# A change to a kernel

A Trainium2 kernel in raw Bass for eight cores. Each change is traced through the code before it is run; then its result is given, and at the end why.

## The inputs

From the reference program:

~~~python
kernel_name = 'mk_hybrid_d1_jaxref_1024_8b525a'
~~~

The reference program's inputs, by name, type and shape, before any split over the cores:

~~~text
L0_attn_a_x: float32 [8, 2048, 1024]
L0_attn_a_w_q: float32 [1024, 1024]
L0_attn_a_w_k: float32 [1024, 1024]
L0_attn_a_w_v: float32 [1024, 1024]
L0_attn_a_w_o: float32 [1024, 1024]
L0_attn_b_Wq: float32 [1024, 1024]
L0_attn_b_Wk: float32 [1024, 1024]
L0_attn_b_Wv: float32 [1024, 1024]
L0_attn_b_Wo: float32 [1024, 1024]
L0_ffn_router_w: float32 [16, 1024]
L0_ffn_correction_bias: float32 [16]
L0_ffn_gate_w: float32 [16, 1024, 256]
L0_ffn_up_w: float32 [16, 1024, 256]
L0_ffn_down_w: float32 [16, 256, 1024]
L0_ffn_shared_gate_w: float32 [2048, 1024]
L0_ffn_shared_up_w: float32 [2048, 1024]
L0_ffn_shared_down_w: float32 [1024, 2048]
~~~

## The kernel

This version passes the check below. Parts that the changes do not touch are left out, as marked.

~~~python
import numpy as np
import ml_dtypes
import concourse.bass as bass
import concourse.mybir as mybir
from concourse.bass_utils import run_bass_kernel_spmd
F32 = mybir.dt.float32
BF16 = mybir.dt.bfloat16
I32 = mybir.dt.int32
AF = mybir.ActivationFunctionType
ALU = mybir.AluOpType
AX = mybir.AxisListType
BF = ml_dtypes.bfloat16
S = 2048
H = 1024
NT = 16
CC = 8
NH = 16
DH = 64
QC = 512
NE = 16
WINDOW = 256
NBLK = 80
NSEQ = 4
SEQ = NBLK // NSEQ
LEAD = 44
SKIP = 4096.0
MAGIC = 12582912.0
ATTN_QK = ("aq", "ak", "bq", "bk")
ATTN_VO = ("av", "ao", "bv", "bo")
def _blocked(wt):
    c, f = wt.shape
    return np.ascontiguousarray(
        wt.reshape(c // 128, 128, f // 128, 128).transpose(2, 1, 0, 3)).reshape(f // 128, 128, c)
def host_prep(ins):
# ... lines 35 to 71 left out
        for kt, lo, hi in segs:
# ... lines 73 to 75 left out
    cf = np.zeros((128, 280), np.float32)
# ... lines 77 to 79 left out
    cf[:, 257] = -0.5
    cf[:, 258:274] = f32["L0_ffn_correction_bias"][None, :]
    cf[:, 274] = 1e-5
    d["cf"] = cf
    cb = np.zeros((128, 416), BF)
    cb[:, 0:128] = np.eye(128).astype(BF)
    cb[0:64, 128] = 1.0
# ... lines 87 to 91 left out
def group_steps(a, qc):
    if a:
        far = [("ones" if kt > 4 * qc else "full", [(kt, 0, QC)]) for kt in range(NT) if not 4 * qc <= kt < 4 * qc + 4]
        diag = [("diag", [(4 * qc + r, 0, QC)]) for r in range(4)]
        return far[:6] + diag + far[6:]
    out = []
    for j, segs in enumerate((((-2, 0, 128), (1, 128, 512)), ((-1, 0, 256), (2, 256, 512)), ((0, 0, 384), (3, 384, 512)))):
        out.append((j, [(4 * qc + kt, lo, hi) for kt, lo, hi in segs if 4 * qc + kt >= 0]))
    return out if qc else [out[2], out[0], out[1]]
def attn_steps(a):
    out = []
    for p in range(CC):
        for qc in range(4):
            g = group_steps(a, qc)
            for j, (kind, segs) in enumerate(g):
                out.append((p, qc, j, j == 0, j == len(g) - 1, kind, segs))
    return out
def attn_walk(a, ahead, steps):
    per = 64 if a else 12
    for p in range(ahead):
        for u in range(8):
            yield "mm", (p, u, 0, 8)
            for i in range(3):
                yield "rope", (p, u, i)
        if p == 0:
            for i in range(5):
                yield "chain", (p, i)
    pending = []
    total = len(steps)
    for n in range(total + 2):
# ... lines 122 to 125 left out
            yield "mask", n - 1
        if n >= 2:
            yield "values", n - 2
            for _ in range(1 if a else 2):
                if pending:
                    yield pending.pop(0)
            if steps[n - 2][4]:
                g = 4 * steps[n - 2][0] + steps[n - 2][1]
                yield "copyout", g
                pending += [("recip", (g, i)) for i in range(4)] + [("finish", g)]
        if p + ahead < CC and n < total:
            if a and k < 48:
                u, r = k // 6, k % 6
# ... lines 139 to 141 left out
                u, r = (k - 6) // 6, (k - 6) % 6
                if r % 2 == 0:
                    yield "rope", (p + 1, u, r // 2)
        if p + 1 < CC and n < total:
            if a and k >= 54 and k % 2 == 0:
                yield "chain", (p + 1, (k - 54) // 2)
            if not a and k < 5:
                yield "chain", (p + 1, k)
        if not a and p + ahead < CC and n < total:
            lo, hi = 64 * k // 12, 64 * (k + 1) // 12
            for m in range(lo, hi):
                yield "mm", (p + ahead, m // 8, m % 8, m % 8 + 1)
                if m % 8 == 7:
                    for i in range(3):
                        yield "rope", (p + ahead, m // 8, i)
    for ev in pending:
        yield ev
def build_nc():
    nc = bass.Bass("TRN2", target_bir_lowering=False)
    ap = {}
    def din(name, shape, dtype=F32):
        ap[name] = nc.dram_tensor(name, list(shape), dtype, kind="ExternalInput").ap()
# ... lines 164 to 175 left out
    yout = nc.dram_tensor("y", [S, H], F32, kind="ExternalOutput").ap()
    def scratch(name, shape, dtype):
        return nc.dram_tensor(name, list(shape), dtype, kind="Internal").ap()
# ... lines 179 to 181 left out
    wbf = scratch("wbf", (NE * 128, 6144), BF16)
    cf = nc.alloc_sbuf_tensor("cf_sb", [128, 280], F32)
    cb = nc.alloc_sbuf_tensor("cb_sb", [128, 416], BF16)
    identf, iota, pcol, neghalf = cf[:, 0:128], cf[:, 128:256], cf[:, 256:257], cf[:, 257:258]
    cbias, epsc = cf[:, 258:274], cf[:, 274:275]
    identb, sel32, maska, ltri = cb[:, 0:128], cb[:, 128:160], cb[:, 160:288], cb[:, 288:416]
    ones = nc.alloc_sbuf_tensor("ones", [128, 128], BF16)
    neg16 = nc.alloc_sbuf_tensor("neg16", [2, 128], F32)
    rw = nc.alloc_sbuf_tensor("rw_sb", [128, 128], BF16)
    w4 = nc.alloc_sbuf_tensor("w4", [128, 64], F32)
    slot_i = nc.alloc_sbuf_tensor("slot_i", [128, 64], I32)
    tok_i = nc.alloc_sbuf_tensor("tok_i", [128, NBLK], I32)
    wrow_i = nc.alloc_sbuf_tensor("wrow_i", [128, NBLK], I32)
    stats = nc.alloc_sbuf_tensor("stats", [128, 12], F32)
    mv = nc.alloc_sbuf_tensor("mv", [128, 4], F32)
    rstd = nc.alloc_sbuf_tensor("rstd", [128, 4], F32)
    nmax = nc.alloc_sbuf_tensor("nmax", [128, 2], F32)
    nred = nc.alloc_sbuf_tensor("nred", [2, 1], F32)
    bias = nc.alloc_sbuf_tensor("bias", [128, 2], F32)
    base = (nc.sbuf_base + 63) // 64 * 64
    assert base + 202 * 1024 <= nc.sbuf_top, (base, nc.sbuf_top)
    def at(name, shape, dtype, kb):
        return nc.alloc_sbuf_tensor_at(name, list(shape), dtype, offset=base + int(kb * 1024))
    XT = at("XT", (128, CC * S), BF16, 0)
    V = at("V", (128, NT * H), BF16, 32)
    WVO = at("WVO", (128, CC * H), BF16, 64)
    xt = [at(f"xt{i}", (128, H), F32, 80 + 4 * i) for i in range(3)]
    xn = [at(f"xn{i}", (128, H), BF16, 92 + 2 * i) for i in range(2)]
    AO = at("AO", (128, CC * S), BF16, 170)
    E = [at(f"E{i}", (128, 1024), BF16, 96 + 2 * i) for i in range(4)]
# ... lines 212 to 216 left out
    Q = [at(f"Q{i}", (128, S), BF16, 122 + 8 * i) for i in range(3)]
    K = [at(f"K{i}", (128, S), BF16, 126 + 8 * i) for i in range(3)]
    rp1 = at("rp1", (128, QC), F32, 146)
    rp2 = at("rp2", (128, QC), F32, 148)
    sq = at("sq", (128, 2 * S), BF16, 154)
    den = at("den", (128, QC), F32, 162)
    num = at("num", (128, QC), F32, 164)
    rcp = at("rcp", (128, QC), F32, 166)
    SL = [at(f"SL{i}", (128, 6144), BF16, 32 + 12 * i) for i in range(NSEQ)]
    XG = [at(f"XG{i}", (128, H), BF16, 80 + 2 * i) for i in range(3)]
    XGT = [at(f"XGT{i}", (128, H), BF16, 86 + 2 * i) for i in range(2)]
# ... lines 228 to 230 left out
    Y = [at(f"Y{i}", (128, H), BF16, 92 + 2 * i) for i in range(2)]
    SGU = [at(f"SGU{i}", (128, 2048), BF16, 96 + 4 * i) for i in range(2)]
    ssil = [at(f"ssil{i}", (128, QC), BF16, 104 + i) for i in range(2)]
    G = [at(f"G{i}", (128, H), BF16, 96 + 2 * i) for i in range(5)]
    G16 = [at(f"G16_{i}", (128, H), BF16, 32 + 2 * i) for i in range(16)]
    HH = at("HH", (128, NT * 2048), BF16, 106)
    SD = at("SDW", (128, 16 * H), BF16, 170)
    rt = {n: at(f"rt_{n}", (128, 256), F32, 32 + i) for i, n in enumerate(
        ("sc", "sb", "msk", "cnt", "ctm", "w", "pre", "cna", "cnb", "slot", "eq"))}
    rg = {n: at(f"rg_{n}", (128, 64), F32, 43 + 0.25 * i) for i, n in enumerate(
        ("gs", "gct", "gtm", "gm", "s1", "s2", "s3", "blk", "row", "sl4", "ta"))}
    re_ = {n: at(f"re_{n}", (128, 16), F32, 46 + 0.0625 * i) for i, n in enumerate(
        ("wsum", "nb", "ca", "cb", "tot"))}
    top8 = at("top8", (128, NT * 8), F32, 47)
    mskb = at("mskb", (128, 256), BF16, 47.5)
    ebl = at("ebl", (128, NBLK * 16), F32, 48)
    eb = at("eb", (128, NBLK), F32, 53)
    eq80 = at("eq80", (128, NBLK), F32, 53.5)
    rowhot = [at(f"rowhot{i}", (128, 512), BF16, 54 + i) for i in range(2)]
    blkeq = at("blkeq", (128, 4 * NBLK), BF16, 56)
    marks = [at(f"marks{i}", (128, 4 * 160), BF16, 57 + 1.25 * i) for i in range(2)]
    tokf = at("tokf", (128, NBLK), F32, 60)
    PP = [nc.alloc_psum_tensor(f"PP{i}", [128, 1024], F32) for i in range(4)]
    P = [PP[i // 2][:, (i % 2) * QC:(i % 2 + 1) * QC] for i in range(8)]
    PB = [PP[i // 2].bitcast(BF16)[:, (i % 2) * 1024:(i % 2 + 1) * 1024] for i in range(8)]
    def sems(*names):
        return {n: nc.alloc_semaphore(n) for n in names}
    ts = sems("const", "fill", "wvo", "rwl", "xl0", "xl1", "xl2", "xs0", "xs1", "xs2", "ad", "cm", "st", "mvs", "eps",
              "rs", "xns", "xd0", "xd1", "tr", "te", "vp", "va", "vd", "lg", "pr", "g0", "g1", "g2", "g3", "g4", *[f"g{i}" for i in range(5, 16)], "cast")
    ATT = ("w0", "w1", "cs", "u", "ra", "ue", "rb", "qk", "sqs", "cn", "cr", "ct", "cx", "cbm", "bia",
           "sc", "ex", "mk", "pv", "ev", "rc", "ao")
    FFN = ("gs0", "gs1", "sdl", "gate", "up", "si", "mu", "sig", "self", "msk", "pfx", "hot", "mark", "tok",
# ... lines 263 to 265 left out
        def __init__(self, a):
            self.a = a
            self.k = 0 if a else 1
            self.ahead = 1 if a else 2
            self.s = sems(*[("a_" if a else "b_") + n for n in ATT])
            self.s = {n[2:]: v for n, v in self.s.items()}
            self.steps = attn_steps(a)
            self.n = len(self.steps)
            self.wq, self.wk = ("aq", "ak") if a else ("bq", "bk")
            self.wo = "ao" if a else "bo"
            self.te0 = 0 if a else 32
        def walk(self):
            return attn_walk(self.a, self.ahead, self.steps)
    TA, TB = Attn(True), Attn(False)
    fs = sems(*["f_" + n for n in FFN])
    fs = {n[2:]: v for n, v in fs.items()}
    TOTAL = dict(gs0=128, gs1=128, sdl=256, gate=64, up=64, si=64, mu=64, sig=1, self=0, msk=1, pfx=1, hot=0,
                 mark=16, tok=3, xg0=27 * 16, xg1=27 * 16, xg2=26 * 16, ws0=320, ws1=320, ws2=320, ws3=320,
                 xt=80, xe=80, gu=80, sl=80, hm=80, ht=80, he=80, bd=80, ya=80, yb=80, ys0=640, ys1=640)
    def row_slot(q):
        if q < 64:
            return G[q % 5], ts[f"g{q % 5}"], 16 * (q // 5 + 1)
        k = (q - 64) % 16
        return G16[k], ts[f"g{k}"], 16 * ((q - 64) // 16 + 1 + len([m for m in range(64) if m % 5 == k]))
    def stored(n):
        return len([m for m in range(16, n + 1) if m % 3 == n % 3])
# ... lines 292 to 296 left out
        def load(t):
            n = 16 * ph + t
            k = n % 3
            if n >= 3:
                if n - 3 >= 16:
                    e.wait_ge(ts[f"xs{k}"], 16 * stored(n - 3))
                if n - 3 < 64:
                    e.wait_ge(ts["xns"], n - 2)
            if ph >= 2:
                e.wait_ge(ts[f"xs{(n - 16) % 3}"], 16 * stored(n - 16))
            src = xres[ph - 1] if ph else xres[0]
            e.dma_start(out=xt[k][:], in_=src[t * 128:(t + 1) * 128, :]).then_inc(ts[f"xl{k}"], 16)
# ... lines 309 to 324 left out
    def tensor_tiles(e, ph):
        if ph == 0:
            e.wait_ge(ts["const"], 32)
        if ph in (1, 3):
            T = (TA, TB)[ph // 2]
# ... lines 330 to 429 left out
    def scalar_tiles(e, ph):
        for t in range(NT + 4):
            n = 16 * ph + t
            if ph in (0, 2) and t >= 4:
                vt = 16 * (ph // 2) + t - 4
                e.wait_ge(ts["vp"], 2 * vt + 1)
                e.copy(V[:, (t - 4) * H:(t - 4) * H + QC], P[6]).then_inc(ts["va"], 1)
            if 2 <= t < NT + 2:
                m = n - 2
                e.wait_ge(ts["tr"], m + 1)
                dst = XT[:].rearrange("p (c s) -> p c s", c=CC)[:, :, (t - 2) * 128:(t - 1) * 128]
                e.copy(dst, PB[4].rearrange("p (c s) -> p c s", c=CC)).then_inc(ts["te"], 1)
    def gpsimd_rstd(e, n):
        e.wait_ge(ts["mvs"], n + 1)
        if n >= 2:
            e.wait_ge(ts["xns"], n - 1)
        r = rstd[:, n % 2:n % 2 + 1]
        e.tensor_tensor(r, mv[:, 2 * (n % 2) + 1:2 * (n % 2) + 2], epsc, ALU.add).then_inc(ts["eps"], 1)
        e.wait_ge(ts["eps"], n + 1)
        e.tensor_tensor(r, r, neghalf, ALU.pow).then_inc(ts["rs"], 1)
    def tensor_attn(e, T):
# ... lines 451 to 453 left out
        def fill(bank, sem, count):
            e.wait_ge(*read_by[bank])
            read_by[bank] = (sem, count)
        for ev, d in T.walk():
            if ev == "mm":
# ... lines 459 to 462 left out
                if lo == 0:
                    e.wait_ge(ts["te"], T.te0 + 4 * qc + 4)
                    if u == 0:
                        e.wait_ge(s[f"w{p % 2}"], 32 * (p // 2 + 1))
# ... lines 467 to 474 left out
                    mm.then_inc(s["u"], 1)
            elif ev == "chain":
                p, i = d
                if i == 0:
                    e.wait_ge(s["sqs"], 8 * p + 8)
                    if p == 0:
                        e.wait_ge(ts["const"], 32)
                        e.wait_ge(ts["fill"], 2)
                    for z in range(2):
                        fill(6 + z, s["cr"], 2 * p + z + 1)
                        for j in range(4):
                            mm = e.matmul(P[6 + z][32 * j:32 * j + 32, :], sel32,
                                          sq[:, z * S + j * QC:z * S + j * QC + QC],
                                          start=True, stop=True, tile_position=(0, 32 * j))
                        mm.then_inc(s["cn"], 1)
                elif i == 2:
                    e.wait_ge(s["cr"], 2 * p + 2)
                    fill(6, s["cx"], p + 1)
                    e.transpose(P[6][0:2, 0:128], nmax[:], identf).then_inc(s["ct"], 1)
                elif i == 4:
                    e.wait_ge(s["cx"], p + 1)
                    fill(7, s["bia"], p + 1)
                    e.matmul(P[7][:, 0:1], neg16[:], nred[:], start=True, stop=True).then_inc(s["cbm"], 1)
            elif ev == "scores":
                n = d
                p, qc, j, first, last, kind, segs = T.steps[n]
                b = 2 * (n % 2)
                if first and qc == 0:
                    e.wait_ge(s["qk"] if a else s["ue"], 8 * (p + 1))
                if n >= 2:
                    e.wait_ge(s["ex"], n - 1)
# ... lines 506 to 557 left out
    def scalar_attn(e, T):
        s, a = T.s, T.a
        for ev, d in T.walk():
            if ev == "scores":
                n = d
                p, qc, j, first, last, kind, segs = T.steps[n]
                if first and qc == 0:
                    e.wait_ge(s["bia"], p + 1)
                e.wait_ge(s["sc"], n + 1)
                if n >= 4:
                    e.wait_ge(s["pv"], n - 3)
                lo = segs[0][1]
                e.activation(E[n % 4][:].rearrange("p (h q) -> p h q", h=2)[:, :, lo:QC],
                             PP[n % 2][:].rearrange("p (h q) -> p h q", h=2)[:, :, lo:QC], AF.Exp,
                             bias=bias[:, p % 2:p % 2 + 1], scale=0.125).then_inc(s["ex"], 1)
            elif ev == "rope" and not a and d[2] == 0:
                p, u, i = d
                n = 8 * p + u
                e.wait_ge(s["u"], n + 1)
                dst = (Q, K)[u % 2][p % 3][:, (u // 2) * QC:(u // 2 + 1) * QC]
                e.copy(dst, P[6 + n % 2]).then_inc(s["ue"], 1)
            elif ev == "copyout" and not a:
                g = d
                e.wait_ge(s["pv"], 12 * (g // 4) + 3 * (g % 4) + 3)
                if g:
                    e.wait_ge(s["ao"], g)
                e.copy(den[:], P[5]).then_inc(s["ev"], 1)
                e.copy(num[:], P[4]).then_inc(s["ev"], 1)
    def vector_attn(e, T):
        s, a = T.s, T.a
        masks = 0
        cut = []
        e.wait_ge(s["cs"], 32 if a else 16)
        for ev, d in T.walk():
            if ev == "rope":
# ... lines 593 to 597 left out
                if i == 0 and a:
                    e.wait_ge(s["u"], n + 1)
                    if n:
                        e.wait_ge(s["qk"], n)
                    e.tensor_mul(rp1[:], pb, csc[:, qc * QC:(qc + 1) * QC]).then_inc(s["ra"], 1)
                    e.stream_shuffle(rp2[:], pb, [(z + 16) % 32 for z in range(32)]).then_inc(s["ue"], 1)
                elif i == 1 and a:
                    e.wait_ge(s["ue"], n + 1)
                    e.tensor_mul(rp2[:], rp2[:], css[:, qc * QC:(qc + 1) * QC]).then_inc(s["rb"], 1)
                    e.wait_ge(s["ra"], n + 1)
                    e.wait_ge(s["rb"], n + 1)
                    e.tensor_add(dst, rp1[:], rp2[:]).then_inc(s["qk"], 1)
                elif i == 2:
                    if a:
                        e.wait_ge(s["qk"], n + 1)
                    else:
                        e.wait_ge(s["ue"], n + 1)
                    if u == 0 and p:
                        e.wait_ge(s["cn"], 2 * p)
                    e.tensor_mul(sq[:, (u % 2) * S + qc * QC:(u % 2) * S + (qc + 1) * QC], dst, dst).then_inc(s["sqs"], 1)
            elif ev == "chain":
                p, i = d
                if i == 1:
                    for z in range(2):
                        e.wait_ge(s["cn"], 2 * p + z + 1)
                        if p:
                            e.wait_ge(s["ct"], p)
                        e.tensor_reduce(nmax[:, z:z + 1], P[6 + z], AX.X, ALU.max).then_inc(s["cr"], 1)
                elif i == 3:
                    e.wait_ge(s["ct"], p + 1)
                    e.tensor_reduce(nred[:], P[6][0:2, 0:128], AX.X, ALU.max).then_inc(s["cx"], 1)
                elif i == 4:
                    e.wait_ge(s["cbm"], p + 1)
                    if p >= 2:
                        e.wait_ge(s["ex"], (64 if a else 12) * (p - 1))
                    e.tensor_copy(bias[:, p % 2:p % 2 + 1], P[7][:, 0:1]).then_inc(s["bia"], 1)
            elif ev == "mask":
                n = d
                p, qc, j, first, last, kind, segs = T.steps[n]
# ... lines 637 to 655 left out
            elif ev == "copyout" and a:
                g = d
                e.wait_ge(s["pv"], 16 * (g + 1))
                if g:
                    e.wait_ge(s["ao"], g)
                e.tensor_copy(den[:], P[5]).then_inc(s["ev"], 1)
                e.tensor_copy(num[:], P[4]).then_inc(s["ev"], 1)
            elif ev == "recip":
                g, i = d
                e.wait_ge(s["ev"], 2 * g + 2)
                if g:
                    e.wait_ge(s["ao"], g)
                e.reciprocal(rcp[:, i * 128:i * 128 + 128], den[:, i * 128:i * 128 + 128]).then_inc(s["rc"], 1)
            elif ev == "finish":
                g = d
                e.wait_ge(s["rc"], 4 * g + 4)
                o = AO[:, (g // 4) * S + (g % 4) * QC:(g // 4) * S + (g % 4 + 1) * QC]
                e.tensor_mul(o, num[:], rcp[:]).then_inc(s["ao"], 1)
    def tensor_ffn(e, f):
        s = fs
        o = {n: f * v for n, v in TOTAL.items()}
        T = (TA, TB)[f]
        ph = 2 * f + 1
        def unit(U, lo, hi):
            hc, qc = U // 4, U % 4
            b = 2 * (U % 2) if U < LEAD else 0
            before = U - 1 if U < LEAD + 1 else U
            if lo == 0:
                e.wait_ge(s[f"gs{hc % 2}"], o["gs0"] + 16 * (hc // 2 + 1))
                e.wait_ge(ts["te"], 16 * ph + 4 * qc + 4)
                if U < 2:
                    e.wait_ge(ts["ad"], 16 * ph)
                else:
                    e.wait_ge(s["si"], o["si"] + before)
            if lo <= 8 < hi and U >= 2:
                e.wait_ge(s["mu"], o["mu"] + before)
            for m in range(lo, hi):
                cc = m % 8
                mm = e.matmul(P[b + m // 8], SGU[hc % 2][:, m * 128:m * 128 + 128],
                              XT[:, cc * S + qc * QC:cc * S + qc * QC + QC], start=(cc == 0), stop=(cc == 7))
                if m == 7:
                    mm.then_inc(s["gate"], 1)
                if m == 15:
                    mm.then_inc(s["up"], 1)
        def prefix():
            e.wait_ge(s["msk"], o["msk"] + 1)
            e.wait_ge(T.s["bia"], 8)
            e.wait_ge(T.s["ue"], 64)
            e.matmul(P[6][:, 0:256], ltri, mskb[:], start=True, stop=True)
            e.matmul(P[7][:, 0:256], ones[:], mskb[:], start=True, stop=True).then_inc(s["pfx"], 1)
        def mark(t):
            if t == 0:
                e.wait_ge(ts["te"], 16 * ph + 16)
            e.wait_ge(s["hot"], 48 * f + 3 * t + 3)
            for k in range(4):
                mm = e.matmul(P[4][:, 0:160], rowhot[t % 2][:, k * 128:k * 128 + 128],
                              marks[t % 2][:, k * 160:k * 160 + 160],
                              start=(t == 0 and k == 0), stop=(t == 15 and k == 3))
            mm.then_inc(s["mark"], 1)
        def turn(i):
            e.wait_ge(s[f"xg{i % 3}"], o[f"xg{i % 3}"] + 16 * (i // 3 + 1))
            if i:
                e.wait_ge(s["xe"], o["xe"] + i)
            for cc in range(CC):
                mm = e.transpose(PB[2][:, cc * 128:cc * 128 + 128], XG[i % 3][:, cc * 128:cc * 128 + 128], identb)
            mm.then_inc(s["xt"], 1)
        def gate_up(i):
            e.wait_ge(s["xe"], o["xe"] + i + 1)
            e.wait_ge(s[f"ws{i % 4}"], o["ws0"] + 16 * (i // 4 + 1))
            if i >= 2:
                e.wait_ge(s["hm"], o["hm"] + i - 1)
                e.wait_ge(s["sl"], o["sl"] + i - 1)
            for cc in range(CC):
                mm = e.matmul(P[4 + i % 2], XGT[i % 2][:, cc * 128:cc * 128 + 128], SL[i % 4][:, cc * 512:cc * 512 + 512],
                              start=(cc == 0), stop=(cc == 7))
            mm.then_inc(s["gu"], 1)
# ... lines 732 to 739 left out
        e.wait_ge(s["mu"], o["mu"] + LEAD)
        e.wait_ge(s["tok"], o["tok"] + 3)
        turn(0)
        gate_up(0)
        for i in range(NBLK):
            if i + 1 < NBLK:
                turn(i + 1)
            unit(LEAD + i // 4, 4 * (i % 4), 4 * (i % 4) + 4)
            e.wait_ge(s["hm"], o["hm"] + i + 1)
            if i:
                e.wait_ge(s["he"], o["he"] + i)
            for j in range(2):
# ... lines 752 to 765 left out
    def scalar_ffn(e, f):
        s = fs
        o = {n: f * v for n, v in TOTAL.items()}
        def silu(U):
            b = 2 * (U % 2) if U < LEAD else 0
            e.wait_ge(s["gate"], o["gate"] + U + 1)
            if U >= 2:
                e.wait_ge(s["mu"], o["mu"] + U - 1)
            e.activation(ssil[U % 2][:], P[b], AF.Silu).then_inc(s["si"], 1)
        def turned(i):
            e.wait_ge(s["xt"], o["xt"] + i + 1)
            if i >= 2:
                e.wait_ge(s["gu"], o["gu"] + i - 1)
            e.copy(XGT[i % 2][:], PB[2]).then_inc(s["xe"], 1)
        def gate(i):
            e.wait_ge(s["gu"], o["gu"] + i + 1)
            if i >= 2:
                e.wait_ge(s["hm"], o["hm"] + i - 1)
            e.activation(sil[i % 2][:], P[4 + i % 2][:, 0:256], AF.Silu).then_inc(s["sl"], 1)
        e.wait_ge(ts["lg"], 16 * (f + 1))
        e.activation(rt["sc"][:], P[5][:, 0:256], AF.Sigmoid).then_inc(s["sig"], 1)
        for U in range(LEAD):
            silu(U)
        turned(0)
        gate(0)
        for i in range(NBLK):
            if i + 1 < NBLK:
                turned(i + 1)
            if i % 4 == 2:
                silu(LEAD + i // 4)
            if i + 1 < NBLK:
                gate(i + 1)
            e.wait_ge(s["bd"], o["bd"] + i + 1)
            if i >= 2:
                e.wait_ge(s[f"ys{i % 2}"], o["ys0"] + 16 * (i // 2))
            e.copy(Y[i % 2][:, 0:QC], P[6]).then_inc(s["ya"], 1)
    own = [0]
    def vector_route(e, f):
        s = fs
        o = {n: f * v for n, v in TOTAL.items()}
        def step(inst):
            inst.then_inc(s["self"], 1)
            own[0] += 1
            e.wait_ge(s["self"], own[0])
        sc, sb, msk, cnt, ctm = (rt[n][:] for n in ("sc", "sb", "msk", "cnt", "ctm"))
        def te(a):
            return a.rearrange("p (t e) -> p t e", e=16)
        e.wait_ge(s["sig"], o["sig"] + 1)
# ... lines 814 to 818 left out
        g4, s1, s2, s3, gm, gc, gt = (
            rg[n][:].rearrange("p (t g) -> p t g", g=4) for n in ("gs", "s1", "s2", "s3", "gm", "gct", "gtm"))
# ... lines 821 to 850 left out
        step(e.tensor_single_scalar(rg["gm"][:], rg["gct"][:], 2.0, ALU.is_lt))
# ... lines 852 to 884 left out
        pre, ca, cb_, slot, eq = (rt[n][:] for n in ("pre", "cna", "cnb", "slot", "eq"))
# ... lines 886 to 924 left out
        for t in range(NT):
            step(e.max(out=top8[:, 8 * t:8 * t + 8], in_=slot[:, 16 * t:16 * t + 16]))
            yield
        sl4, blk, row, ta = rg["sl4"][:], rg["blk"][:], rg["row"][:], rg["ta"][:]
        step(e.tensor_copy(sl4.rearrange("p (t k) -> p t k", k=4),
                           top8[:].rearrange("p (t k) -> p t k", k=8)[:, :, 0:4]))
        yield
# ... lines 932 to 938 left out
        yield
        e.tensor_copy(slot_i[:], sl4).then_inc(s["tok"], 1)
        yield
        step(e.tensor_tensor(ebl[:].rearrange("p (b e) -> p b e", e=16),
                             iota[:, 0:NBLK].rearrange("p (b e) -> p b e", e=1).broadcast_to((128, NBLK, 16)),
                             ba.rearrange("p (b e) -> p b e", b=1).broadcast_to((128, NBLK, 16)), ALU.is_ge))
        yield
# ... lines 946 to 957 left out
        yield
        e.tensor_copy(wrow_i[:], eb[:]).then_inc(s["tok"], 1)
        yield
        for t in range(NT):
# ... lines 962 to 971 left out
            e.tensor_tensor(rowhot[t % 2][:].rearrange("p (k r) -> p k r", k=4),
                            iota.rearrange("p (k r) -> p k r", k=1).broadcast_to((128, 4, 128)),
                            r4.broadcast_to((128, 4, 128)), ALU.is_equal).then_inc(s["hot"], 1)
            e.tensor_scalar_mul(m3[:, :, 0:NBLK], q4, pcol).then_inc(s["hot"], 1)
            e.tensor_scalar_mul(m3[:, :, NBLK:160], q4, float(t)).then_inc(s["hot"], 1)
            yield
            if t == 0:
                sl3, w3 = (a.rearrange("p (t k) -> p t k", k=4) for a in (sl4, w4[:]))
                for k in range(4):
                    step(e.tensor_tensor(te(eq), te(slot), sl3[:, :, k:k + 1].broadcast_to((128, 16, 16)), ALU.is_equal))
                    yield
                    step(e.tensor_mul(eq, eq, w))
                    yield
                    step(e.tensor_reduce(w3[:, :, k], te(eq), AX.X, ALU.add))
                    yield
        e.wait_ge(s["mark"], o["mark"] + 16)
        step(e.tensor_copy(tokf[:], P[4][:, 0:NBLK]))
        yield
        step(e.scalar_tensor_tensor(tokf[:], P[4][:, NBLK:160], 128.0, tokf[:], ALU.mult, ALU.add))
        yield
        e.tensor_copy(tok_i[:], tokf[:]).then_inc(s["tok"], 1)
    def vector_ffn(e, f):
        s = fs
        o = {n: f * v for n, v in TOTAL.items()}
        def mul(U):
            hc, qc = U // 4, U % 4
            b = (2 * (U % 2) if U < LEAD else 0) + 1
            e.wait_ge(s["si"], o["si"] + U + 1)
            e.wait_ge(s["up"], o["up"] + U + 1)
            e.tensor_tensor(HH[:].rearrange("p (t h c) -> p t h c", t=16, h=16)[:, 4 * qc:4 * qc + 4, hc, :],
                            ssil[U % 2][:].rearrange("p (t c) -> p t c", t=4),
                            P[b].rearrange("p (t c) -> p t c", t=4), ALU.mult).then_inc(s["mu"], 1)
        def hidden(i):
            e.wait_ge(s["sl"], o["sl"] + i + 1)
            if i:
                e.wait_ge(s["ht"], o["ht"] + i)
            e.tensor_mul(hb[:], sil[i % 2][:], P[4 + i % 2][:, 256:512]).then_inc(s["hm"], 1)
# ... lines 1009 to 1013 left out
        for _ in route:
# ... lines 1015 to 1030 left out
    def sync_ffn(e, f):
        s = fs
        o = {n: f * v for n, v in TOTAL.items()}
        for i in range(NBLK):
            b = (i % NSEQ) * SEQ + i // NSEQ
            e.wait_ge(s["ya"], o["ya"] + i + 1)
            e.wait_ge(s["yb"], o["yb"] + i + 1)
            e.dma_start(out=yd[f][b * 128:(b + 1) * 128, :], in_=Y[i % 2][:]).then_inc(s[f"ys{i % 2}"], 16)
    def gpsimd_sgu(e, f, hc):
        if hc >= 2:
            e.wait_ge(fs["up"], 64 * f + 4 * (hc - 1))
        else:
            T = (TA, TB)[f]
            e.wait_ge(T.s["pv"], T.n)
        e.dma_start(out=SGU[hc % 2][:], in_=ap["sgu"][hc]).then_inc(fs[f"gs{hc % 2}"], 16)
    def gpsimd_ffn(e, f, last_row):
        s = fs
        o = {n: f * v for n, v in TOTAL.items()}
        ph = 2 * f + 1
        e.wait_ge(ts["pr"], 16 * ph)
        for hc in range(16):
            e.dma_start(out=SD[:, hc * H:hc * H + H], in_=ap["sd"][hc]).then_inc(s["sdl"], 16)
        for hc in range(2, 12):
            gpsimd_sgu(e, f, hc)
        e.wait_ge(ts["cast"], 16 * 48)
        for k in range(3):
            n = max(m for m in range(16 * ph, 16 * ph + 16) if m % 3 == k)
            e.wait_ge(ts[f"xs{k}"], 16 * stored(n))
        for k in range(2):
            e.wait_ge(ts[f"xd{k}"], 128 * (f + 1))
        e.wait_ge(s["tok"], o["tok"] + 3)
        for i in range(NBLK):
            b = (i % NSEQ) * SEQ + i // NSEQ
            if i >= 3:
                e.wait_ge(s["xt"], o["xt"] + i - 2)
            e.indirect_dma_start(out=XG[i % 3][:], out_offset=None, in_=xnd[f],
                                 in_offset=bass.IndirectOffsetOnAxis(ap=tok_i[:, b:b + 1], axis=0)).then_inc(s[f"xg{i % 3}"], 16)
            if i >= 4:
                e.wait_ge(s["bd"], o["bd"] + i - 3)
            e.indirect_dma_start(out=SL[i % 4][:], out_offset=None, in_=wbf,
                                 in_offset=bass.IndirectOffsetOnAxis(ap=wrow_i[:, b:b + 1], axis=0),
                                 bounds_check=last_row, oob_is_err=False).then_inc(s[f"ws{i % 4}"], 16)
            if i in (4, 20, 36, 52):
                gpsimd_sgu(e, f, 12 + i // 16)
    def gpsimd_sums(e, f):
        ph = 2 * f + 2
        e.wait_ge(fs["up"], 64 * (f + 1))
        e.wait_ge(fs["mu"], 64 * (f + 1))
        e.wait_ge(fs["ys0"], 640 * (f + 1))
        e.wait_ge(fs["ys1"], 640 * (f + 1))
        for t in range(NT + 1):
            if t < NT:
                for k in range(4):
                    q = 64 * f + 4 * t + k
                    rows, sem, count = row_slot(q)
                    ring = 16 if f else 5
                    if q >= 64 * f + ring:
                        e.wait_ge(ts["cm"], q - ring + 1)
                    e.indirect_dma_start(out=rows[:], out_offset=None, in_=yd[f],
                                         in_offset=bass.IndirectOffsetOnAxis(ap=slot_i[:, 4 * t + k:4 * t + k + 1], axis=0)).then_inc(sem, 16)
            if t and ph < 4:
                gpsimd_rstd(e, 16 * ph + t - 1)
            if ph == 2 and t == 3:
                gpsimd_pair(e, TB, 0)
                gpsimd_pair(e, TB, 1)
    def gpsimd_vo(e, name):
        for cc in range(CC):
            e.dma_start(out=WVO[:, cc * H:cc * H + H], in_=ap[name][cc]).then_inc(ts["wvo"], 16)
    def gpsimd_pair(e, T, p):
        if p >= 2:
            e.wait_ge(T.s["u"], 8 * (p - 1))
        elif not T.a:
            e.wait_ge(ts["pr"], 18)
        for z, n in enumerate((T.wq, T.wk)):
            e.dma_start(out=wqk[p % 2][:, z * 1024:z * 1024 + 1024], in_=ap[n][p]).then_inc(T.s[f"w{p % 2}"], 16)
    with nc.Block() as block:
        @block.tensor
        def _(e):
            tensor_tiles(e, 0)
            tensor_attn(e, TA)
            tensor_tiles(e, 1)
            tensor_ffn(e, 0)
            tensor_tiles(e, 2)
            tensor_attn(e, TB)
            tensor_tiles(e, 3)
            tensor_ffn(e, 1)
            tensor_tiles(e, 4)
        @block.vector
        def _(e):
            e.memset(ones[:], 1.0).then_inc(ts["fill"], 1)
            e.memset(neg16[:], -1.0 / 16).then_inc(ts["fill"], 1)
            vector_tiles(e, 0)
            vector_attn(e, TA)
            vector_tiles(e, 1)
            vector_ffn(e, 0)
            vector_tiles(e, 2)
            vector_attn(e, TB)
            vector_tiles(e, 3)
            vector_ffn(e, 1)
            vector_tiles(e, 4)
        @block.scalar
        def _(e):
            scalar_tiles(e, 0)
            scalar_attn(e, TA)
            scalar_tiles(e, 1)
            scalar_ffn(e, 0)
            scalar_tiles(e, 2)
            scalar_attn(e, TB)
            scalar_tiles(e, 3)
            scalar_ffn(e, 1)
        @block.gpsimd
        def _(e):
# ... lines 1143 to 1154 left out
            for p in range(CC):
                if p + 2 < CC:
                    gpsimd_pair(e, TA, p + 2)
                for i in range(6):
# ... lines 1159 to 1161 left out
                    e.dma_start(out=wbf[r0:r0 + 128, c0:c0 + 2048],
                                in_=ap["wexp"][r0:r0 + 128, c0:c0 + 2048]).then_inc(ts["cast"], 16)
            gpsimd_sgu(e, 0, 0)
            gpsimd_sgu(e, 0, 1)
# ... lines 1166 to 1170 left out
            gpsimd_sums(e, 0)
            e.wait_ge(ts["vp"], 64)
            gpsimd_vo(e, "bo")
            for p in range(2, CC):
                gpsimd_pair(e, TB, p)
            gpsimd_sgu(e, 1, 0)
            gpsimd_sgu(e, 1, 1)
            for n in range(48, 64):
# ... lines 1179 to 1183 left out
        def _(e):
            e.dma_start(out=cf[:], in_=ap["cf"]).then_inc(ts["const"], 16)
            e.dma_start(out=cb[:], in_=ap["cb"]).then_inc(ts["const"], 16)
            sync_tiles(e, 0)
            e.dma_start(out=csc[:], in_=ap["csc"]).then_inc(TA.s["cs"], 16)
            e.dma_start(out=css[:], in_=ap["css"]).then_inc(TA.s["cs"], 16)
            sync_tiles(e, 1)
            sync_ffn(e, 0)
# ... lines 1192 to 1201 left out
def kernel(**inputs):
    return _run(inputs)
# ... lines 1204 to 1217 left out
~~~

## The check

Each version is built for the chip and then run in the instruction-level simulator with its race detector on. The run must end, and the outputs must be finite and agree with the reference within bounds. A version can fail by a data race, a semaphore race, a deadlock, NaN or inf, wrong values, a read of memory that it has not written, or a refusal by the build. The simulator fills memory that was never written with NaN and refuses most reads of bytes that still belong to an earlier tile.

## Change 1, to the kernel above

~~~diff
--- before.py
+++ after.py
@@ -126,13 +126,12 @@
             yield "mask", n - 1
         if n >= 2:
             yield "values", n - 2
-            for _ in range(1 if a else 2):
-                if pending:
-                    yield pending.pop(0)
+            if pending:
+                yield pending.pop(0)
             if steps[n - 2][4]:
                 g = 4 * steps[n - 2][0] + steps[n - 2][1]
                 yield "copyout", g
-                pending += [("recip", (g, i)) for i in range(4)] + [("finish", g)]
+                pending += ([("recip", (g, i)) for i in range(4)] if a else []) + [("finish", g)]
         if p + ahead < CC and n < total:
             if a and k < 48:
                 u, r = k // 6, k % 6
@@ -145,8 +144,8 @@
         if p + 1 < CC and n < total:
             if a and k >= 54 and k % 2 == 0:
                 yield "chain", (p + 1, (k - 54) // 2)
-            if not a and k < 5:
-                yield "chain", (p + 1, k)
+            if not a and k % 2 == 0 and k < 10:
+                yield "chain", (p + 1, k // 2)
         if not a and p + ahead < CC and n < total:
             lo, hi = 64 * k // 12, 64 * (k + 1) // 12
             for m in range(lo, hi):
@@ -238,7 +237,7 @@
     rt = {n: at(f"rt_{n}", (128, 256), F32, 32 + i) for i, n in enumerate(
         ("sc", "sb", "msk", "cnt", "ctm", "w", "pre", "cna", "cnb", "slot", "eq"))}
     rg = {n: at(f"rg_{n}", (128, 64), F32, 43 + 0.25 * i) for i, n in enumerate(
-        ("gs", "gct", "gtm", "gm", "s1", "s2", "s3", "blk", "row", "sl4", "ta"))}
+        ("gs", "gct", "gtm", "gm", "s1", "s2", "s3", "sl4"))}
     re_ = {n: at(f"re_{n}", (128, 16), F32, 46 + 0.0625 * i) for i, n in enumerate(
         ("wsum", "nb", "ca", "cb", "tot"))}
     top8 = at("top8", (128, NT * 8), F32, 47)
@@ -246,10 +245,11 @@
     ebl = at("ebl", (128, NBLK * 16), F32, 48)
     eb = at("eb", (128, NBLK), F32, 53)
     eq80 = at("eq80", (128, NBLK), F32, 53.5)
-    rowhot = [at(f"rowhot{i}", (128, 512), BF16, 54 + i) for i in range(2)]
-    blkeq = at("blkeq", (128, 4 * NBLK), BF16, 56)
-    marks = [at(f"marks{i}", (128, 4 * 160), BF16, 57 + 1.25 * i) for i in range(2)]
-    tokf = at("tokf", (128, NBLK), F32, 60)
+    rowhot = [at(f"rowhot{i}", (128, 512), BF16, 69 + i) for i in range(2)]
+    blkeq = at("blkeq", (128, 4 * NBLK), BF16, 71)
+    marks = [at(f"marks{i}", (128, 4 * 160), BF16, 72 + 1.25 * i) for i in range(2)]
+    tokf = at("tokf", (128, NBLK), F32, 75)
+    rg["blk"], rg["row"] = (at(f"rg_{n}", (128, 64), F32, kb) for n, kb in (("blk", 76), ("row", 76.25)))
     PP = [nc.alloc_psum_tensor(f"PP{i}", [128, 1024], F32) for i in range(4)]
     P = [PP[i // 2][:, (i % 2) * QC:(i % 2 + 1) * QC] for i in range(8)]
     PB = [PP[i // 2].bitcast(BF16)[:, (i % 2) * 1024:(i % 2 + 1) * 1024] for i in range(8)]
@@ -570,19 +570,15 @@
                 e.activation(E[n % 4][:].rearrange("p (h q) -> p h q", h=2)[:, :, lo:QC],
                              PP[n % 2][:].rearrange("p (h q) -> p h q", h=2)[:, :, lo:QC], AF.Exp,
                              bias=bias[:, p % 2:p % 2 + 1], scale=0.125).then_inc(s["ex"], 1)
-            elif ev == "rope" and not a and d[2] == 0:
-                p, u, i = d
-                n = 8 * p + u
-                e.wait_ge(s["u"], n + 1)
-                dst = (Q, K)[u % 2][p % 3][:, (u // 2) * QC:(u // 2 + 1) * QC]
-                e.copy(dst, P[6 + n % 2]).then_inc(s["ue"], 1)
             elif ev == "copyout" and not a:
                 g = d
                 e.wait_ge(s["pv"], 12 * (g // 4) + 3 * (g % 4) + 3)
                 if g:
                     e.wait_ge(s["ao"], g)
-                e.copy(den[:], P[5]).then_inc(s["ev"], 1)
+                e.activation(den[:], P[5], AF.Ln).then_inc(s["ev"], 1)
                 e.copy(num[:], P[4]).then_inc(s["ev"], 1)
+                e.wait_ge(s["ev"], 2 * g + 1)
+                e.activation(rcp[:], den[:], AF.Exp, scale=-1.0).then_inc(s["rc"], 1)
     def vector_attn(e, T):
         s, a = T.s, T.a
         masks = 0
@@ -601,6 +597,9 @@
                         e.wait_ge(s["qk"], n)
                     e.tensor_mul(rp1[:], pb, csc[:, qc * QC:(qc + 1) * QC]).then_inc(s["ra"], 1)
                     e.stream_shuffle(rp2[:], pb, [(z + 16) % 32 for z in range(32)]).then_inc(s["ue"], 1)
+                elif i == 0:
+                    e.wait_ge(s["u"], n + 1)
+                    e.tensor_copy(dst, pb).then_inc(s["ue"], 1)
                 elif i == 1 and a:
                     e.wait_ge(s["ue"], n + 1)
                     e.tensor_mul(rp2[:], rp2[:], css[:, qc * QC:(qc + 1) * QC]).then_inc(s["rb"], 1)
@@ -668,7 +667,9 @@
                 e.reciprocal(rcp[:, i * 128:i * 128 + 128], den[:, i * 128:i * 128 + 128]).then_inc(s["rc"], 1)
             elif ev == "finish":
                 g = d
-                e.wait_ge(s["rc"], 4 * g + 4)
+                e.wait_ge(s["rc"], 4 * g + 4 if a else g + 1)
+                if not a:
+                    e.wait_ge(s["ev"], 2 * g + 2)
                 o = AO[:, (g // 4) * S + (g % 4) * QC:(g // 4) * S + (g % 4 + 1) * QC]
                 e.tensor_mul(o, num[:], rcp[:]).then_inc(s["ao"], 1)
     def tensor_ffn(e, f):
@@ -740,11 +741,12 @@
         e.wait_ge(s["mu"], o["mu"] + LEAD)
         e.wait_ge(s["tok"], o["tok"] + 3)
         turn(0)
+        turn(1)
         gate_up(0)
         for i in range(NBLK):
-            if i + 1 < NBLK:
-                turn(i + 1)
             unit(LEAD + i // 4, 4 * (i % 4), 4 * (i % 4) + 4)
+            if i + 2 < NBLK:
+                turn(i + 2)
             e.wait_ge(s["hm"], o["hm"] + i + 1)
             if i:
                 e.wait_ge(s["he"], o["he"] + i)
@@ -787,10 +789,11 @@
         for U in range(LEAD):
             silu(U)
         turned(0)
+        turned(1)
         gate(0)
         for i in range(NBLK):
-            if i + 1 < NBLK:
-                turned(i + 1)
+            if i + 2 < NBLK:
+                turned(i + 2)
             if i % 4 == 2:
                 silu(LEAD + i // 4)
             if i + 1 < NBLK:
@@ -925,7 +928,7 @@
         for t in range(NT):
             step(e.max(out=top8[:, 8 * t:8 * t + 8], in_=slot[:, 16 * t:16 * t + 16]))
             yield
-        sl4, blk, row, ta = rg["sl4"][:], rg["blk"][:], rg["row"][:], rg["ta"][:]
+        sl4, blk, row = rg["sl4"][:], rg["blk"][:], rg["row"][:]
         step(e.tensor_copy(sl4.rearrange("p (t k) -> p t k", k=4),
                            top8[:].rearrange("p (t k) -> p t k", k=8)[:, :, 0:4]))
         yield
@@ -939,6 +942,14 @@
         yield
         e.tensor_copy(slot_i[:], sl4).then_inc(s["tok"], 1)
         yield
+        sl3, w3 = (a.rearrange("p (t k) -> p t k", k=4) for a in (sl4, w4[:]))
+        for k in range(4):
+            step(e.tensor_tensor(te(eq), te(slot), sl3[:, :, k:k + 1].broadcast_to((128, 16, 16)), ALU.is_equal))
+            yield
+            step(e.tensor_mul(eq, eq, w))
+            yield
+            step(e.tensor_reduce(w3[:, :, k], te(eq), AX.X, ALU.add))
+            yield
         step(e.tensor_tensor(ebl[:].rearrange("p (b e) -> p b e", e=16),
                              iota[:, 0:NBLK].rearrange("p (b e) -> p b e", e=1).broadcast_to((128, NBLK, 16)),
                              ba.rearrange("p (b e) -> p b e", b=1).broadcast_to((128, NBLK, 16)), ALU.is_ge))
@@ -975,15 +986,6 @@
             e.tensor_scalar_mul(m3[:, :, 0:NBLK], q4, pcol).then_inc(s["hot"], 1)
             e.tensor_scalar_mul(m3[:, :, NBLK:160], q4, float(t)).then_inc(s["hot"], 1)
             yield
-            if t == 0:
-                sl3, w3 = (a.rearrange("p (t k) -> p t k", k=4) for a in (sl4, w4[:]))
-                for k in range(4):
-                    step(e.tensor_tensor(te(eq), te(slot), sl3[:, :, k:k + 1].broadcast_to((128, 16, 16)), ALU.is_equal))
-                    yield
-                    step(e.tensor_mul(eq, eq, w))
-                    yield
-                    step(e.tensor_reduce(w3[:, :, k], te(eq), AX.X, ALU.add))
-                    yield
         e.wait_ge(s["mark"], o["mark"] + 16)
         step(e.tensor_copy(tokf[:], P[4][:, 0:NBLK]))
         yield
@@ -1048,11 +1050,21 @@
         o = {n: f * v for n, v in TOTAL.items()}
         ph = 2 * f + 1
         e.wait_ge(ts["pr"], 16 * ph)
-        for hc in range(16):
-            e.dma_start(out=SD[:, hc * H:hc * H + H], in_=ap["sd"][hc]).then_inc(s["sdl"], 16)
+        def block_weights(i):
+            b = (i % NSEQ) * SEQ + i // NSEQ
+            e.indirect_dma_start(out=SL[i % 4][:], out_offset=None, in_=wbf,
+                                 in_offset=bass.IndirectOffsetOnAxis(ap=wrow_i[:, b:b + 1], axis=0),
+                                 bounds_check=last_row, oob_is_err=False).then_inc(s[f"ws{i % 4}"], 16)
         for hc in range(2, 12):
             gpsimd_sgu(e, f, hc)
-        e.wait_ge(ts["cast"], 16 * 48)
+            if hc < 10:
+                for z in (2 * hc - 4, 2 * hc - 3):
+                    e.dma_start(out=SD[:, z * H:z * H + H], in_=ap["sd"][z]).then_inc(s["sdl"], 16)
+            if hc == 9:
+                e.wait_ge(ts["cast"], 16 * 48)
+                e.wait_ge(s["tok"], o["tok"] + 2)
+                for i in range(3):
+                    block_weights(i)
         for k in range(3):
             n = max(m for m in range(16 * ph, 16 * ph + 16) if m % 3 == k)
             e.wait_ge(ts[f"xs{k}"], 16 * stored(n))
@@ -1067,9 +1079,8 @@
                                  in_offset=bass.IndirectOffsetOnAxis(ap=tok_i[:, b:b + 1], axis=0)).then_inc(s[f"xg{i % 3}"], 16)
             if i >= 4:
                 e.wait_ge(s["bd"], o["bd"] + i - 3)
-            e.indirect_dma_start(out=SL[i % 4][:], out_offset=None, in_=wbf,
-                                 in_offset=bass.IndirectOffsetOnAxis(ap=wrow_i[:, b:b + 1], axis=0),
-                                 bounds_check=last_row, oob_is_err=False).then_inc(s[f"ws{i % 4}"], 16)
+            if i >= 3:
+                block_weights(i)
             if i in (4, 20, 36, 52):
                 gpsimd_sgu(e, f, 12 + i // 16)
     def gpsimd_sums(e, f):
~~~

### Trace

1. Diff, hunk by hunk.
 - `attn_walk`: one `pending` pop per step; no `recip` events for B; B's chain events move from k = 0..4 to k = 0, 2, 4, 6, 8.
 - `rg`: `ta` dropped, `sl4` moves to index 7; `rowhot`, `blkeq`, `marks`, `tokf`, `blk`, `row` move to 69–76.5 KiB.
 - `scalar_attn`: B's rope copy removed; copyout does Ln into `den`, a copy into `num`, then Exp into `rcp` with `rc`.
 - `vector_attn`: B's rope i = 0 becomes a `tensor_copy` incrementing `ue`; `finish` waits `rc` g+1 and `ev` 2g+2.
 - `tensor_ffn`/`scalar_ffn`: `turn`/`turned` run two blocks ahead (PB[2], XG, XGT, `xt`, `xe`).
 - `vector_route`: the w4 steps move ahead of `ebl`.
 - `gpsimd_ffn`: SD loads interleaved with SGU loads; `cast` and `tok` +2 waits at hc = 9; SL 0..2 loaded early.

2. FFN lookahead. Does `turn(i+2)` overwrite PB[2] too soon? It waits `xe` ≥ i+2, meaning `turned(i+1)` has copied it out, in scalar iteration i−1. `turned(i+2)` waits `gu` ≥ i+1 before reusing XGT[i%2], so `gate_up(i)` has read it. First trip: `turn(1)` needs `xe` ≥ 1 from `turned(0)`, and `turned(1)` needs `xt` ≥ 2, which precedes `gate_up(0)`. Middle, i = 19: XG(21) is issued after weights(20), which needs `bd` ≥ 17, and after `gpsimd_sgu(13)`, which needs `up` ≥ 48; unit 47 ends at i = 15. Last: `turn(79)` runs at i = 77. No cycle shows.

3. Early SL loads. SL0..2 cover 32–68 KiB; SL3 covers 68–80. After `tok` ≥ o+2 the printed route reads `row`/`blk`, `rowhot`, `marks`, `blkeq` and `tokf`, all from 69 up, plus constants. `sl4`, `eq`, `slot` and `w` feed w4 through `step`, which waits on completion, before `wrow_i`. The `slot_i` copy, which has no `step`, is counted in `tok`. SL3 is loaded only inside the loop, after `tok` ≥ o+3. `cast` is awaited before the first load. The clobber suspicion closes for printed lines.

4. Does the `tok` wait at hc = 9 block SGU 10 and 11? Units 40 onward need them, so the route must reach its second `tok` by about `mul(39)`. The rate of route steps per unit is in left-out lines of `vector_ffn`; this stays open. SD is complete: hc = 2..9 loads z = 0..15, so `sdl` still reaches 256.

5. B's softmax divide. `den` receives Ln of P[5]; the Exp waits `ev` ≥ 2g+1, the Ln's increment, the first of group g on the same engine. `finish` waits `rc` g+1 and `ev` 2g+2, so `num` is ready. Reuse of `den`, `num`, `rcp` is held by `ao` ≥ g on the scalar side. With one pop per step, `finish` comes out at the next values event, before the next copyout three steps later. All operands are legal for ScalarE. This part is sound.

6. B's chain spacing. For p = 0 the walk emits chain (1, i) and mm/rope of pair 2. With per = 12, mm ranges are `64*k//12` to `64*(k+1)//12`: k = 0 gives m = 0..4, k = 1 gives 5..9, k = 2 gives 10..15. Each k emits its chain event before its mm events, and ropes follow m % 8 == 7. Lines 122–125 are partly left out, but A's use of k up to 62 with per = 64 fits k = n mod per.

7. Banks. Chain i = 0 writes P[6] and P[7] and records through `fill(6 + z, s["cr"], 2 * p + z + 1)` that bank 6 may be overwritten only after `cr` ≥ 3 (p = 1). Unit n = 16 (pair 2, u = 0) also uses P[6 + 16 % 2] = P[6], as the removed scalar line `e.copy(dst, P[6 + n % 2])` shows for B.

8. Order before the change: k = 0, chain 0, then m 0..4 of unit 16; k = 1, chain 1 (vector reduces P[6], `cr` 3 and 4), then m 5..9 and rope (2, 0). Vector reaches chain 1 before that rope, so TensorE can pass its wait on `cr`.

9. Order after: k = 0, chain 0 and the start of unit 16; k = 1, no chain event, the rest of unit 16, then rope (2, 0, 0) on VectorE; k = 2, chain 1. VectorE's rope runs `e.wait_ge(s["u"], n + 1)`, that is `u` ≥ 17. That increment comes from unit 16's last matmul. Unit 16 must first wait `cr` ≥ 3. The only `cr` increments are VectorE's chain i = 1 reductions, which now stand after this rope in the same stream.

10. Could something else release it? TensorE's queue keeps matmuls in program order, so unit 16 cannot be bypassed. Earlier `cr` increments total 2, from chain (0, 1). VectorE is strict FIFO by the Trainium skill's TensorE page, and a wait blocks its stream. Moving the copy back to ScalarE would not matter either, since rope i = 2 waits `ue`. Nothing breaks the cycle.

11. The exact line where mm calls `fill` is in left-out lines of `tensor_attn`. The helper exists to guard banks 6 and 7, and without it unit 16 would overwrite P[6] while nothing ordered the reduction before it. The old order would then also have raced, and that version passes. So the wait is there.

12. Later chain steps matter less: the stop comes at the first pair, p = 0, k = 1 of attention B, on every schedule. Phase A is untouched by the spacing. Step 4's open point lies in the FFN and could only give the same class sooner.

13. Weighing: the softmax, lookahead and buffer moves close on printed waits. The chain spacing makes VectorE wait on `u` ≥ 17 while TensorE waits on `cr` ≥ 3. The forecast is a deadlock in attention B.

Verdict before the run: it deadlocks (chance of passing: 5 in 100).

### Result

The version deadlocked.

~~~text
DeadlockException: Deadlock detected!
simulate(): machine quiescent with 5 timeline(s) still parked — deadlock:
  Core 0: PE waits for DVE, DVE waits for PE.
  Core 0: PE is stuck at I-11310 (EventSemaphore, just before kernel.py:472): b_cr (Sem175) is 2 and must be >= 3. DVE I-22262 (TensorReduce, kernel.py:624) would add 1, but comes 9 instructions after I-22253, where DVE is stuck; 13 more instructions would add to it.
  Core 0: DVE is stuck at I-22253 (EventSemaphore, just before kernel.py:602): b_u (Sem168) is 16 and must be >= 17. PE I-11320 (Matmult, kernel.py:472) would add 1, but comes 10 instructions after I-11310, where PE is stuck; 47 more instructions would add to it.
  Core 0: ACT is stuck at I-27257 (EventSemaphore, just before kernel.py:570): b_sc (Sem180) is 1 and must be >= 2. PE I-11317 (Matmult, kernel.py:508) would add 1, but comes 7 instructions after I-11310, where PE is stuck; 94 more instructions would add to it.
  Core 0: PL is stuck at I-29724 (EventSemaphore, just before kernel.py:1116): b_u (Sem168) is 16 and must be >= 24. PE I-11320 (Matmult, kernel.py:472) would add 1, but comes 10 instructions after I-11310, where PE is stuck; 47 more instructions would add to it.
  Core 0: SP is stuck at I-30940 (EventSemaphore, just before kernel.py:318): ad (Sem110) is 32 and must be >= 33. DVE I-22815 (TensorTensor, kernel.py:402) would add 1, but comes 562 instructions after I-22253, where DVE is stuck; 31 more instructions would add to it.
~~~

## Trying a fix

Step 9 found this: `b_cr` 2 of 3 holds PE, `b_u` 16 of 17 holds DVE. The rewritten `k % 2 == 0` condition did it. Chain 2 at k = 4 would also stop, inside unit 18 on P[6]. A repair must fit the steps to the banks; other spread steps do.

~~~diff
--- before.py
+++ after.py
@@ -145,6 +145,6 @@
             if a and k >= 54 and k % 2 == 0:
                 yield "chain", (p + 1, (k - 54) // 2)
-            if not a and k % 2 == 0 and k < 10:
-                yield "chain", (p + 1, k // 2)
+            if not a and k in (0, 1, 5, 6, 9):
+                yield "chain", (p + 1, (0, 1, 5, 6, 9).index(k))
         if not a and p + ahead < CC and n < total:
             lo, hi = 64 * k // 12, 64 * (k + 1) // 12
~~~

Chain 1 at k = 1 precedes unit 16's copy. Chain 2 at k = 5 finds P[6] between units 18 and 20, and chain 3 at k = 6 precedes unit 20. Chain 4 at k = 9 falls between units, after unit 21's copy freed P[7]. The bias still precedes the next pair. The risk is a left-out line that ties a chain step to a certain k, or a race that the deadlock hid; both seem unlikely. Chance of passing: 87 in 100.

The patched version gave wrong values.

~~~text
output 0 (8, 2048, 1024): relative error 5.551e-02 (under 2e-2 is asked for); farthest at (0, 0, 95): 1.0788692235946655 for 4.484647750854492
~~~

### A second try, on top of the first

The first fault is gone: the run ends, and values fail that the deadlock hid. The message says 5.551e-02 against 2e-2, farthest in row 0, 1.0788692235946655 for 4.484647750854492. The change's only new arithmetic is B's divide, `AF.Ln` on P[5], then Exp with `scale=-1.0`; the rest moves copies, loads and steps. `bias` is minus one sixteenth of the summed largest squared norms, one bound for a whole pair, so P[5] can be tiny. Row 0 of the causal window has the fewest keys. Likely such sums leave the range that the Ln table serves; step 5 checked order, not range. A repair needs a reciprocal exact at any such size. VectorE's `reciprocal` inside `finish` supplies it, still without `recip` events; a scale inside Ln would rest on a guessed range.

~~~diff
--- before.py
+++ after.py
@@ -576,8 +576,6 @@
                 if g:
                     e.wait_ge(s["ao"], g)
-                e.activation(den[:], P[5], AF.Ln).then_inc(s["ev"], 1)
+                e.copy(den[:], P[5]).then_inc(s["ev"], 1)
                 e.copy(num[:], P[4]).then_inc(s["ev"], 1)
-                e.wait_ge(s["ev"], 2 * g + 1)
-                e.activation(rcp[:], den[:], AF.Exp, scale=-1.0).then_inc(s["rc"], 1)
     def vector_attn(e, T):
         s, a = T.s, T.a
@@ -668,7 +666,10 @@
             elif ev == "finish":
                 g = d
-                e.wait_ge(s["rc"], 4 * g + 4 if a else g + 1)
                 if not a:
                     e.wait_ge(s["ev"], 2 * g + 2)
+                    if g:
+                        e.wait_ge(s["ao"], g)
+                    e.reciprocal(rcp[:], den[:]).then_inc(s["rc"], 1)
+                e.wait_ge(s["rc"], 4 * g + 4 if a else g + 1)
                 o = AO[:, (g // 4) * S + (g % 4) * QC:(g // 4) * S + (g % 4 + 1) * QC]
                 e.tensor_mul(o, num[:], rcp[:]).then_inc(s["ao"], 1)
~~~

`den` again holds the plain sum, and the divide is the arithmetic of the passing kernel in one instruction. `rc` gains one per group, awaited as g + 1; `ev` 2g + 2 covers both copies, and `ao` g guards `rcp`, `den` and `num`. The order adds no wait on a later event. The risk is that the wrong values come instead from a left-out line, such as one behind the moved w4 steps. Chance of passing: 80 in 100.

The patched version passed the check.

The run confirms both patches together: the spread steps hold, and B's wrong values came from the Ln/Exp divide. It does not tell Ln from Exp, nor show any range, and no chip ran it. The patch cures but gives up ScalarE's divide. The new `ao` wait repeats what `ev` 2g + 2 implies. For "exact at any such size", nothing printed shows exactness. "Fewest keys" rests on left-out masks.

## Why change 1 failed

Two rules decide the case. The first is about order. A bank's next user waits for the release that `fill` recorded, so with in-order streams, which the Trainium skill's TensorE page gives (VectorE strict FIFO, matmuls in order), the releasing reduction must stand ahead of any wait on that user's result. Before the change the placement k = 0 to 4 protected this: each reduction preceded the next rope on its bank, and no chain matmul took a bank with an open unit. A chip running these waits would hang as well; not run.

The second rule is about values. Order and legal operands do not make Exp of a negated Ln equal to a reciprocal. The Trainium skill's page on ScalarE activation tables describes an activation function as piecewise cubics fitted to an error bound, with saturation cubics outside the fitted binades. Before the change VectorE's `reciprocal` on the plain sum protected `finish`. That a small sum left Ln's fitted range is likely, not shown.

The trace in hindsight. Steps 7 to 10 decided the deadlock, and they hold.

Three steps are partly false. Step 5 ends "This part is sound": its waits hold, but once the deadlock was gone the values failed, and they passed with the divide back on VectorE. Step 13 repeats this by counting the softmax as closed "on printed waits". In step 12, "the stop comes at the first pair, p = 0, k = 1", holds for VectorE. TensorE stops at k = 0, before m 0 to 4 of unit 16: score step 1 (I-11317) is still ahead of it. Step 12 also passes over chain 2 at k = 4, where unit 18 is open on P[6].

The first result confirms step 6's guess at k and step 11's inference that unit 16 waits on `cr`, both resting on left-out lines. It also settles step 4 for the first FFN, since the engines had reached attention B. The patched version ran the second FFN and passed, so the lookahead, the early loads and the buffer moves stand in both layers.

To carry over. When a software-pipelined walk moves the event that releases a PSUM bank, check for the bank's next user that the releasing instruction still precedes, in its own engine's stream, any wait on that user's result. When a change swaps a reciprocal for Ln and Exp, check the values that reach it as well as the waits.
